# A change to a kernel

A Trainium2 kernel in raw Bass. Each change is traced through the code before it is run; then its result is given, and at the end why.

## The inputs

From the reference program:

~~~python
kernel_name = 'mk_gps_d1_gnn_r8_33d41a'
~~~

The reference program's inputs, by name, type and shape:

~~~text
x: float32 [6250, 256]
src: int32 [100000]
dst: int32 [100000]
L0_gnn_W: float32 [256, 256]
L0_mix_wq: float32 [256, 256]
L0_mix_bq: float32 [256]
L0_mix_wk: float32 [256, 256]
L0_mix_bk: float32 [256]
L0_mix_wv: float32 [256, 256]
L0_mix_bv: float32 [256]
L0_mix_wo: float32 [256, 256]
L0_mix_bo: float32 [256]
L0_ffn_Wr: float32 [256, 8]
L0_ffn_br: float32 [8]
L0_ffn_ln_g: float32 [8, 256]
L0_ffn_ln_b: float32 [8, 256]
L0_ffn_W1: float32 [8, 256, 1024]
L0_ffn_b1: float32 [8, 1024]
L0_ffn_W2: float32 [8, 1024, 256]
L0_ffn_b2: float32 [8, 256]
~~~

## The kernel

This version passes the check below. Parts that the changes do not touch are left out, as marked.

~~~python
import concourse.bass as bass
from concourse import mybir
from contextlib import ExitStack
F32, BF16, I32, I16 = mybir.dt.float32, mybir.dt.bfloat16, mybir.dt.int32, mybir.dt.int16
ALU = mybir.AluOpType
ACT = mybir.ActivationFunctionType
AX = mybir.AxisListType
P = 128
N_NODES = 6250
D = 256
KD = D // P
NT = -(-N_NODES // P)
LAST = N_NODES - (NT - 1) * P
N_EDGES = 100000
DEPTH = 32
LN_EPS = 1e-5
EC = 784
FULL = N_EDGES // P
REST = N_EDGES - FULL * P
TPARTS, TPART = 7, NT // 7
HB = EC // NT
GT = 2
GN = GT * P
NGR = -(-NT // GT)
NBK = NGR + 1
ROW = 4
SORTN = 864
GSTEPS = 9
NG = SORTN // (8 * GSTEPS)
GV = 8 * GSTEPS
GR = GV // ROW
RPC = P // ROW
CODE = 13
MASK = (1 << 2 * CODE) - 1
FLAG = 0x40000000
PAD = NGR * GN
UNROLL = 4
BATCHES = 4
NROWS = SORTN // ROW
ROWS_MAX = (N_EDGES + (ROW - 1) * NGR * P) // ROW
CHUNKS_MAX = (ROWS_MAX + (RPC - 1) * NGR) // RPC
STEPS = -(-CHUNKS_MAX // (BATCHES * UNROLL))
CHUNKS = STEPS * BATCHES * UNROLL
CG = 8
CPAD = CG * P
E = 8
TOPK = 2
H = 1024
KH = H // P
ST = (N_NODES * TOPK - E) // P + E
SLOTS = ST * P
LGROUPS = [range(a, b) for a, b in zip((0, 6, 16, 32), (6, 16, 32, NT))]
NPAIR = (NT + 1) // 2
PICKS = TOPK * NT
PC = 14
assert EC % NT == 0 and SORTN % (8 * GSTEPS) == 0 and NT % 4 == 1 and ST % 2 == 1
CT_DVE = 14
HG = 4
# ... lines 59 to 64 left out
class Chain:
    def __init__(self, eng, sem):
        self.eng, self.sem, self.count = eng, sem, 0
    def add(self, ins):
        self.count += 1
        return ins.then_inc(self.sem, 1)
    def sync(self):
        self.eng.wait_ge(self.sem, self.count)
    def link(self, ins):
        self.add(ins)
        self.sync()
def when(eng, tick, sem, value):
    if not isinstance(value, int):
        eng.wait_ge(sem, value)
        eng.sem_inc(tick, 1)
    elif value > 0:
        eng.wait_ge(sem, value)
def tiles(eng, body, slots=2):
    for t in range(slots):
        body(t, t)
    with eng.Fori(1, NT // slots) as i:
        for s in range(slots):
            body(i * slots + s, s)
    for t in range(NT // slots * slots, NT):
        body(t, t % slots)
def gps_layer(nc, x, src, dst, src_rest, dst_rest, gnn_w, wq, bq, wkv, bkv, wo, bo,
              wr, br, ln_gT, ln_bT, w1, b1, w2, b2, out):
    ctx = ExitStack()
    with ctx:
        def sb(name, words, dt=F32):
            return ctx.enter_context(nc.sbuf_tensor(name, [P, words], dt))
        def sem(name):
            return ctx.enter_context(nc.semaphore(name))
        def dram(name, shape, dt):
            return nc.dram_tensor(name, shape, dt, kind="Internal").ap()
        table = dram("table", [NT * P, D], F32)
        edge_rows = dram("edge_rows", [CPAD * RPC, ROW], I32)
        chunk_groups = dram("chunk_groups", [CPAD // UNROLL], I32)
        token_x = dram("token_x", [NT * P, D], F32)
        sums = dram("sums", [(NT + 1) * P, D], F32)
        gates = dram("gates", [(PICKS + 1) * P, 1], F32)
        slot_experts = dram("slot_experts", [P], I32)
        W1A = sb("W1A", E * KD * H)
        W2A = sb("W2A", E * KH * D)
        ACC = sb("ACC", (NT + 1) * D)
        CONST = sb("CONST", 4 * P)
        SMALL = sb("SMALL", 27 * 50)
        BIG = sb("BIG", 5650)
        S1, S2 = KD * NT * P, NT * D
        def piece(area, at, n, dt=F32):
            words = n if dt in (F32, I32) else (n + 1) // 2
            ap = area[:, at:at + words]
            return ap if dt == F32 else ap.bitcast(dt)
        def grid(area, at, a, b, dt=F32):
            return piece(area, at, a * b, dt).rearrange("p (a b) -> p a b", b=b)
        ident, iota, tri, ones = (CONST[:, k * P:(k + 1) * P] for k in range(4))
        acc = grid(ACC, 0, NT + 1, D)
        def small(k, n=NT, dt=F32):
            return piece(SMALL, 50 * k, n, dt)
        rstd, nmr, mask, dinv, junk = (small(k) for k in range(5))
# ... lines 125 to 128 left out
        sdeg, dinv2, var2 = small(7), small(8), small(0)
# ... lines 130 to 132 left out
        xr = grid(W2A, 0, NT, D)
# ... lines 134 to 155 left out
        zeros = W2A[:, S2 + 3528:S2 + 3528 + D]
# ... lines 157 to 162 left out
        NF = SORTN - EC
# ... lines 164 to 168 left out
        NH = P // DEPTH
        kv_ext = grid(W1A, S1 + 640, KD, P + NH)
        ksum = piece(W1A, S1 + 1152, KD)
        q_neg, q_exp, q_relu = (piece(W1A, S1 + 1200 + 256 * k, D) for k in range(3))
        mixed, mixedT = piece(W1A, S1 + 1968, D), grid(W1A, S1 + 2224, KD, P)
        q_den = piece(W1A, S1 + 2480, KD * NH)
        raw, src_u, dst_u, same = (piece(BIG, 1024 * k, CPAD, I32) for k in range(4))
        raw3 = grid(BIG, 0, CG, P, I32)
        lo_f, dst_f, same_f = piece(BIG, 1024, CPAD), piece(BIG, 2048, CPAD), piece(BIG, 3072, CPAD)
        G = [grid(BIG, UNROLL * D * s, UNROLL, D) for s in range(BATCHES)]
        dst_T, lo_neg = piece(W2A, S2, CHUNKS, I32), piece(W2A, S2 + CHUNKS, CHUNKS)
        OH = [grid(area, at, UNROLL, GN) for area, at in ((BIG, 4098), (W2A, S2 + 2 * CHUNKS))]
        group_row = W2A[0:1, S2 + 2976:S2 + 2976 + CPAD // UNROLL].bitcast(I32)
        iota2 = piece(W2A, S2 + 3232, GN)
        idx_s = [piece(W2A, S2 + 3784 + UNROLL * s, UNROLL, I32) for s in range(BATCHES)]
        NE = NT * E
        R0 = KD * H * 4 + E * D
        logits, pick0, pick1, both, tmp, rank, totals, runs = (grid(W1A, R0 + NE * k, NT, E) for k in range(8))
        xs2 = [grid(BIG, 512 * s, 2, D) for s in range(4)]
        x2T = [grid(BIG, 2048 + 512 * s, 2 * KD, P) for s in range(4)]
        wr_s, br_s = grid(BIG, 5448, KD, E), piece(BIG, 5464, E)
# ... lines 190 to 214 left out
        B = [ctx.enter_context(nc.psum_tensor(f"B{k}", [P, 512], F32)) for k in range(8)]
        tk_v, tk_a, tk_t, tk_g, tk_s = (sem(n) for n in ("tk_v", "tk_a", "tk_t", "tk_g", "tk_s"))
        dve_steps, act_steps, pool_steps = sem("dve_steps"), sem("act_steps"), sem("pool_steps")
# ... lines 218 to 234 left out
        sums_done = sem("sums_done")
        stage_ready, scat = sem("stage_ready"), [sem("scat0"), sem("scat1")]
        table_ready, table_out = sem("table_ready"), sem("table_out")
        wo_in, kvbd_ready = sem("wo_in"), sem("kvbd_ready")
        q_terms, q_ps, q_mixed, q_mixedT_ps, q_mixedT, q_out, q_added = (
            sem("q_terms"), sem("q_ps"), sem("q_mixed"), sem("q_mixedT_ps"), sem("q_mixedT"), sem("q_out"), sem("q_added"))
        raw_in, unpacked, unp_T, unp_out = sem("raw_in"), sem("unpacked"), sem("unp_T"), sem("unp_out")
        idx_ready, gath, onehot_ready, seg, added = (
            sem("idx_ready"), [[sem(f"gath{s}_{k}") for k in range(UNROLL // 2)] for s in range(BATCHES)], sem("onehot_ready"), sem("seg"), sem("added"))
        w1_in, w2_in, lnb_in, b2_in = [sem(f"w1_in{s}") for s in range(4)], sem("w2_in"), sem("lnb_in"), sem("b2_in")
        router_in, norm2_ready = sem("router_in"), sem("norm2_ready")
        x2T_ps, x2T_ready, logit_ps = sem("x2T_ps"), sem("x2T_ready"), sem("logit_ps")
        res_ready, pc_rows = sem("res_ready"), sem("pc_rows")
        pick_ready, gap_ready, gap_exp, ranks_ps, places_ready = (
            sem("pick_ready"), sem("gap_ready"), sem("gap_exp"), sem("ranks_ps"), sem("places_ready"))
# ... lines 250 to 260 left out
        def _(sp):
# ... lines 262 to 264 left out
            with nc.allow_non_contiguous_dma(reason="one edge per partition"):
                sp.dma_start(srcI[0:REST, FULL:FULL + 1], src_rest).then_inc(edges_in, 16)
                sp.dma_start(dstI[0:REST, FULL:FULL + 1], dst_rest).then_inc(edges_in, 16)
            sp.dma_start(bias_in3[:, 0:2 * D], bkv.to_broadcast([3, 2 * D])).then_inc(bias3_in, 16)
            sp.dma_start(bias_in3[:, 2 * D:3 * D], bo.to_broadcast([3, D])).then_inc(bias3_in, 16)
            sp.dma_start(xr[:, 0:NT - 1, :], x[0:(NT - 1) * P, :].rearrange("(t p) d -> p t d", p=P)).then_inc(x_in_s, 16)
            sp.dma_start(xr[0:LAST, NT - 1, :], x[(NT - 1) * P:N_NODES, :]).then_inc(x_in_s, 16)
            sp.dma_start(wkv_s, wkv.rearrange("(k p) n -> p k n", p=P)).then_inc(weights_in, 16)
            sp.dma_start(gw_s, gnn_w.rearrange("(k p) n -> p k n", p=P)).then_inc(weights_in, 16)
            sp.dma_start(wq_s, wq.rearrange("(k p) n -> p k n", p=P)).then_inc(weights_in, 16)
            sp.dma_start(bqc, bq).then_inc(weights_in, 16)
            sp.wait_ge(consts_ready, 1)
            sp.dma_start(edge_rows.rearrange("(p a) r -> p (a r)", p=P).rearrange("p (m z) -> p m z", z=D),
                         zeros.bitcast(I32).rearrange("p (m z) -> p m z", m=1).to_broadcast([P, CPAD * P // P // D, D])
                         ).then_inc(cleared_edges, 16)
            sp.dma_start(gates.rearrange("(c p) o -> c (p o)", p=P)[PICKS:PICKS + 1, :], zeros[0:1, 0:P]).then_inc(gates_out, 16)
            sp.wait_ge(cgroup_row, 1)
            sp.dma_start(chunk_groups.rearrange("(j p) -> j p", p=P // UNROLL), chunk_wI).then_inc(cgroup_out, 16)
            for k in range(TPARTS):
                sp.wait_ge(table_ready, k + 1)
                ts_ = slice(k * TPART, (k + 1) * TPART)
                sp.dma_start(table.rearrange("(t p) d -> p t d", p=P)[:, ts_, :], acc[:, ts_, :]).then_inc(table_out, 16)
            sp.dma_start(wo_s, wo.rearrange("(k p) n -> p k n", p=P)).then_inc(wo_in, 16)
            for s in range(2):
                sp.wait_ge(scat[s], 16 * GR * ((NG + 1 - s) // 2))
            sp.wait_ge(kv_done, NT)
            sp.wait_ge(cgroup_out, 16)
            sp.dma_start(raw3, edge_rows.rearrange("(j p a) r -> p j (a r)", p=P, a=RPC)).then_inc(raw_in, 16)
            sp.dma_start(group_row, chunk_groups.rearrange("(o n) -> o n", o=1)).then_inc(group_row_in, 16)
            sp.dma_start(wr_s, wr.rearrange("(k p) e -> p k e", p=P)).then_inc(router_in, 16)
            sp.dma_start(br_s, br.to_broadcast([P, E])).then_inc(router_in, 16)
            sp.wait_ge(q_added, NT)
            sp.dma_start(g_s, ln_gT.rearrange("(k p) e -> p k e", p=P)).then_inc(lnb_in, 16)
            sp.dma_start(b_s, ln_bT.rearrange("(k p) e -> p k e", p=P)).then_inc(lnb_in, 16)
            sp.dma_start(b1_s, b1).then_inc(lnb_in, 16)
            sp.dma_start(b2_all, b2.rearrange("e (o n) -> o (e n)", o=1).to_broadcast([P, E * D])).then_inc(b2_in, 16)
            sp.wait_ge(cleared_edges, 16)
            sp.wait_ge(added, BATCHES * STEPS * UNROLL)
            for j in range(NPAIR):
                n = min(2, NT - 2 * j)
# ... lines 305 to 315 left out
            def expert_of(t):
                return nc.sync.value_load(expert_row[0:1, bass.ds(t, 1)], min_val=0, max_val=E - 1)
            def load_w1(t, s):
                e = expert_of(t)
                when(sp, tk_s, hid_ps, t - 3)
                sp.dma_start(w1_buf[s], w1[bass.ds(e, 1), :, :].rearrange("o (k p) n -> p (o k) n", p=P)).then_inc(w1_in[s], 16)
# ... lines 322 to 324 left out
            sp.dma_start(gates[0:PICKS * P, :].rearrange("(c t p) o -> t c (p o)", c=TOPK, t=NT),
                         gates_T.rearrange("t (c p) -> t c p", c=TOPK)).then_inc(gates_out, 16)
            sp.wait_ge(res_ready, 1)
            sp.dma_start(sums.rearrange("(t p) d -> p t d", p=P), acc).then_inc(sums_set, 16)
            with sp.Fori(1, ST // 4) as i:
                for s in range(4):
# ... lines 331 to 338 left out
        def _(pool):
# ... lines 340 to 383 left out
            def scatter_group(g, s):
                when(pool, tk_g, stage_ready, g + 1)
                for j in range(GR):
                    pool.indirect_dma_start(edge_rows, bass.IndirectOffsetOnAxis(ap=row_at[s][:, j:j + 1], axis=0),
                                            stage_raw[s][:, ROW * j:ROW * (j + 1)], None).then_inc(scat[s], 16)
            with pool.Fori(0, NG // 2) as i:
                for s in range(2):
                    scatter_group(i * 2 + s, s)
            pool.wait_ge(table_out, 16 * TPARTS)
            def gather_batch(n, h):
                when(pool, tk_g, idx_ready, n + 1)
                for u in range(UNROLL):
                    if u % 2 == 0:
                        when(pool, tk_g, seg, (n - BATCHES) * UNROLL + u + 2)
                    pool.indirect_dma_start(G[h][:, u, :], None, table,
                                            bass.IndirectOffsetOnAxis(ap=idx_s[h][:, u:u + 1], axis=0)).then_inc(gath[h][u // 2], 16)
            for h in range(BATCHES):
                gather_batch(h, h)
            with pool.Fori(1, STEPS) as i:
                for h in range(BATCHES):
                    gather_batch(i * BATCHES + h, h)
            for s in range(4):
                pool.wait_ge(xs_out[s], 16 * ((NPAIR + 3 - s) // 4))
            def gather_x(t):
                if t >= 4:
                    pool.wait_ge(xsT_ps, t - 3)
                pool.indirect_dma_start(x_in[t % 4], None, token_x,
                                        bass.IndirectOffsetOnAxis(ap=slot_token[:, t:t + 1], axis=0)).then_inc(xs_in[t % 4], 16)
            def gather_gate(t):
                pool.indirect_dma_start(slot_gate[:, t:t + 1], None, gates,
                                        bass.IndirectOffsetOnAxis(ap=slot_pick[:, t:t + 1], axis=0)).then_inc(gate_in[t % 4], 16)
            def scatter_y(t):
                pool.wait_ge(y_ready, t + 1)
                if t >= 1:
                    pool.wait_ge(y_sent[(t - 1) % 2], 16 * ((t + 1) // 2))
                pool.indirect_dma_start(sums, bass.IndirectOffsetOnAxis(ap=slot_row[:, t:t + 1], axis=0),
                                        y_out[t % 2], None, compute_op=ALU.add).then_inc(y_sent[t % 2], 16)
            pool.wait_ge(slots_ready, 1)
            for t in range(4):
# ... lines 423 to 436 left out
        def _(dve):
            ch = Chain(dve, dve_steps)
            def tt(o, a, b, op):
                return dve.tensor_tensor(o, a, b, op)
            def ts(o, a, s1, op0, s2=None, op1=ALU.bypass):
                return dve.tensor_scalar(o, a, s1, s2, op0, op1)
            def scan(o, a):
                return dve.tensor_tensor_scan(o, ones[:, 0:a.shape[1]], a, 0.0, ALU.mult, ALU.add)
# ... lines 445 to 523 left out
            def onehots(t, s):
                when(dve, tk_v, oh_free, t - 1)
                lo = lo_of[:, bass.ds(t * HB, HB)].unsqueeze(1).to_broadcast([P, P, HB])
                hi = hi_of[:, bass.ds(t * HB, HB)].unsqueeze(1).to_broadcast([P, NT, HB])
                tt(oh_lo[s], digits, lo, ALU.is_equal)
                tt(oh_hi[s], digits[:, 0:NT, :], hi, ALU.is_equal).then_inc(oh_ready, 1)
# ... lines 530 to 606 left out
            def divide(t):
                when(dve, tk_v, q_ps, t + 1)
                when(dve, tk_v, q_mixedT_ps, t)
                res = B[5][:, :].rearrange("p (g n) -> p g n", g=KD)
                den = q_den.rearrange("p (g h) -> p g h", g=KD)
                ts(den, res[:, :, P:P + NH], 1e-6, ALU.add)
                dve.drain()
                dve.reciprocal(q_den, q_den)
                dve.drain()
                tt(mixed.rearrange("p (g h d) -> p g h d", g=KD, h=NH), res[:, :, 0:P].rearrange("p g (h d) -> p g h d", h=NH),
                   den.unsqueeze(3).to_broadcast([P, KD, NH, DEPTH]), ALU.mult).then_inc(q_mixed, 1)
            def add_attention(t):
                dve.drain()
                when(dve, tk_v, q_out, t + 1)
                a = acc[:, bass.ds(t, 1), :].rearrange("p o d -> p (o d)")
                dve.scalar_tensor_tensor(out=a, in0=B[7][:, 0:D], scalar=sdeg[:, bass.ds(t, 1)], in1=a,
                                         op0=ALU.mult, op1=ALU.add).then_inc(q_added, 1)
            def add_inputs(t):
                dve.drain()
                a = acc[:, bass.ds(t, 1), :].rearrange("p o d -> p (o d)")
                xt = xr[:, bass.ds(t, 1), :].rearrange("p o d -> p (o d)")
                dve.scalar_tensor_tensor(out=a, in0=xt, scalar=sdeg[:, bass.ds(t, 1)], in1=a, op0=ALU.mult, op1=ALU.add)
            dve.wait_ge(raw_in, 16)
            ch.add(ts(src_u, raw, CODE, ALU.logical_shift_right))
            ch.add(ts(dst_u, raw, (1 << CODE) - 1, ALU.bitwise_and))
            ch.sync()
            ch.link(tt(same_f, src_u, dst_u, ALU.is_equal))
            ch.add(ts(dst_f, dst_u, float(NT * P - 1), ALU.min))
            ch.link(ts(raw, src_u, GN - 1, ALU.bitwise_and))
            ch.link(dve.scalar_tensor_tensor(out=lo_f, in0=same_f, scalar=float(2 * GN), in1=raw, op0=ALU.mult, op1=ALU.add))
            dve.sem_inc(unpacked, 1)
            for k in range(4):
                dve.wait_ge(unp_T, k + 1)
                n = min(512, CHUNKS - 512 * (k % 2))
                to = (dst_T, lo_neg)[k // 2][:, 512 * (k % 2):512 * (k % 2) + n]
                ch.add(dve.tensor_copy(to, B[k][:, 0:n]) if k < 2 else ts(to, B[k][:, 0:n], -1.0, ALU.mult))
            ch.sync()
            dve.sem_inc(unp_out, 1)
            dve.wait_ge(group_row_in, 16)
            def groups_of(n):
                return nc.vector.value_load(group_row[0:1, bass.ds(n, 1)], min_val=0, max_val=(1 << 5 * UNROLL) - 1)
            def add_sums(n):
                word = groups_of(n)
                for u in range(UNROLL):
                    g = ((word >> 5 * u) & 31).with_bounds(max_val=NGR - 1)
                    at = g * (GT * D)
                    dve.compute_val(at)
                    dve.drain()
                    when(dve, tk_v, seg, n * UNROLL + u + 1)
                    a = ACC[:, bass.ds(at, GT * D)]
                    tt(a, a, B[u][:, :], ALU.add).then_inc(added, 1)
            def add_step(i):
                add_sums(i * BATCHES)
                if not isinstance(i, int) or i < NT:
                    divide(i)
                add_sums(i * BATCHES + 1)
                if not isinstance(i, int) or i > 0:
                    add_attention(i - 1)
                add_sums(i * BATCHES + 2)
                if not isinstance(i, int) or i < NT:
                    add_inputs(i)
                add_sums(i * BATCHES + 3)
            def add_batches(i):
                for h in range(BATCHES):
                    add_sums(i * BATCHES + h)
            dve.wait_ge(table_out, 16 * TPARTS)
            add_step(0)
            with dve.Fori(1, NT) as i:
                add_step(i)
            add_step(NT)
            add_batches(NT + 1)
            with dve.Fori(NT + 2, STEPS) as i:
# ... lines 679 to 681 left out
            def statistics(g):
                for t in g:
                    dve.bn_stats(stats2[:, t:t + 1, :], acc[:, t:t + 1, :])
                dve.drain()
# ... lines 686 to 703 left out
            def scales(k, g):
                part = slice(g.start, g.stop)
                dve.wait_ge(std_out, k + 3)
                dve.reciprocal(rstd2[:, part], stat_root[:, 0, part])
                dve.drain()
                tt(rstd2[:, part], rstd2[:, part], dinv[:, part], ALU.mult)
                dve.drain()
                dve.scalar_tensor_tensor(out=nmr2[:, part], in0=small(18)[:, part], scalar=-0.5, in1=rstd2[:, part],
                                         op0=ALU.mult, op1=ALU.mult)
                dve.drain()
                dve.sem_inc(norm2_ready, 1)
# ... lines 715 to 796 left out
            def slot_digits(g, s):
                def cols(a, rows):
                    return a[:, bass.ds(g * PC, PC)].unsqueeze(1).to_broadcast([P, rows, PC])
                when(dve, tk_v, pc_used, g - 1)
                tt(pc_at[s], pc_digits, cols(slot_at, P), ALU.is_equal)
                tt(pc_tile[s], pc_digits[:, 0:ST, :], cols(slot_tile, ST), ALU.is_equal)
                dve.drain()
                dve.sem_inc(pc_ready, 1)
                tt(pc_tokens[s][:, 0:ST, :], pc_tile[s], cols(pick_col, ST), ALU.mult)
                dve.drain()
                dve.sem_inc(pc_ready, 1)
# ... lines 808 to 835 left out
            def expert_of(t):
                return nc.vector.value_load(expert_row[0:1, bass.ds(t, 1)], min_val=0, max_val=E - 1)
            def inputs(t, s):
                e = expert_of(t)
                when(dve, tk_v, xsT_ps, t + 1)
                when(dve, tk_v, hid_ps, t - 1)
                for k in range(KD):
                    last = ts(x_inT[s][:, k, :], B[6][:, s * D + k * P:s * D + (k + 1) * P], g_s[:, k, bass.ds(e, 1)], ALU.mult,
                              b_s[:, k, bass.ds(e, 1)], ALU.add)
                last.then_inc(xsT_ready, 1)
            def outputs(t, s):
                e = expert_of(t)
                when(dve, tk_v, y_ps, t + 1)
                tt(y_plain, B[7][:, 0:D], b2_all[:, bass.ds(e * D, D)], ALU.add).then_inc(y_free, 1)
                dve.drain()
                when(dve, tk_v, gate_in[s], (t - s) * 4 + 16)
                when(dve, tk_v, y_sent[s % 2], (t - s % 2) * 8)
                ts(y_out[s % 2], y_plain, slot_gate[:, bass.ds(t, 1)], ALU.mult).then_inc(y_ready, 1)
                dve.drain()
            def step(t, s):
                if not isinstance(t, int) or t + 2 < ST:
                    inputs(t + 2, s % 2)
                outputs(t, s)
# ... lines 859 to 871 left out
        def _(act):
            ch = Chain(act, act_steps)
            def cp(o, i, fn=ACT.Copy, **kw):
                return nc.scalar.activation(o, i, fn, **kw)
# ... lines 876 to 881 left out
            act.wait_ge(std_in, 1)
            cp(col[12][:, 0:NT], col[10][:, 0:NT], ACT.Sqrt).then_inc(std_out, 1)
            act.wait_ge(norm_ready, 1)
            act.wait_ge(weights_in, 64)
            def normalize(t, s):
                when(act, tk_a, t_ready, t - 1)
                xt = xr[:, bass.ds(t, 1), :].rearrange("p o d -> p (o d)")
                cp(xn[s], xt, ACT.Identity, scale=rstd[:, bass.ds(t, 1)], bias=nmr[:, bass.ds(t, 1)]).then_inc(xn_ready, 1)
            def transposed(t, s):
                when(act, tk_a, t_ready, t + 1)
                when(act, tk_a, hq_ready, t - 1)
                cp(xnT[s], B[0][:, s * D:(s + 1) * D].rearrange("p (g n) -> p g n", g=KD)).then_inc(xnT_ready, 1)
            def keys_values(t):
                when(act, tk_a, kv_ready, t + 1)
# ... lines 896 to 906 left out
            def features_queries(t):
                when(act, tk_a, hq_ready, t + 1)
                cp(acc[:, bass.ds(t, 1), :].rearrange("p o d -> p (o d)"), B[2][:, 0:D])
                for g in range(KD):
                    last = cp(q_all[:, g, bass.ds(t * P, P)], B[2][:, D + g * P:D + (g + 1) * P], ACT.Identity,
                              bias=bqc[:, g:g + 1])
                last.then_inc(proj_out, 1)
            def project(t, s):
                normalize(t + 1, 1 - s)
                keys_values(t)
                transposed(t + 1, 1 - s)
                features_queries(t)
# ... lines 919 to 927 left out
            act.wait_ge(std_in, 2)
            cp(col[12][:, 0:NT], col[9][:, 0:NT], ACT.Sqrt).then_inc(std_out, 1)
            act.wait_ge(wo_in, 16)
            def query_terms(t, part):
                qt = q_all[:, :, bass.ds(t * P, P)]
                g3 = lambda a: a.rearrange("p (g n) -> p g n", g=KD)
                if part == 0:
                    when(act, tk_a, q_ps, t)
                    cp(g3(q_neg), qt, ACT.Relu, scale=-1.0)
                elif part == 1:
                    cp(g3(q_relu), qt, ACT.Relu)
                else:
                    act.drain()
                    cp(q_exp, q_neg, ACT.Exp, scale=-1.0).then_inc(q_terms, 1)
            def transposed_mix(t):
                when(act, tk_a, q_mixedT_ps, t + 1)
                when(act, tk_a, q_out, t)
                cp(mixedT, B[4][:, 0:D].rearrange("p (g n) -> p g n", g=KD)).then_inc(q_mixedT, 1)
            def indices(n, h):
                for half in gath[h]:
                    when(act, tk_a, half, (n - h) * (32 // BATCHES))
                act.copy(idx_s[h], dst_T[:, bass.ds(n * UNROLL, UNROLL)]).then_inc(idx_ready, 1)
            def onehots(n, h):
                when(act, tk_a, seg, (n - 1) * UNROLL)
                for u in range(UNROLL):
                    cp(OH[h % 2][:, u, :], iota2, ACT.Abs, bias=lo_neg[:, bass.ds(n * UNROLL + u, 1)])
                act.drain()
                cp(OH[h % 2], OH[h % 2], ACT.Relu, scale=-1.0, bias=ones[:, 0:1]).then_inc(onehot_ready, 1)
            def index_step(i):
                for h in range(BATCHES):
                    if h == 3 and (not isinstance(i, int) or i > 0):
                        transposed_mix(i - 1)
                    indices(i * BATCHES + h + 1, (h + 1) % BATCHES)
                    if h < 3 and (not isinstance(i, int) or i < NT):
                        query_terms(i, h)
                    onehots(i * BATCHES + h, h)
            act.wait_ge(unp_out, 1)
            indices(0, 0)
            index_step(0)
            with act.Fori(1, NT) as i:
                index_step(i)
            index_step(NT)
            with act.Fori(NT + 1, STEPS - 1) as i:
                for h in range(BATCHES):
                    indices(i * BATCHES + h + 1, (h + 1) % BATCHES)
                    onehots(i * BATCHES + h, h)
            for h in range(BATCHES):
                if h < BATCHES - 1:
                    indices((STEPS - 1) * BATCHES + h + 1, h + 1)
                onehots((STEPS - 1) * BATCHES + h, h)
            def transposed_x2(j):
                n = min(2, NT - 2 * j)
                act.wait_ge(x2T_ps, j + 1)
                if j >= 4:
                    act.wait_ge(logit_ps, 2 * (j - 4) + 2)
                cp(x2T[j % 4][:, 0:n * KD, :], B[j % 4][:, 0:n * D].rearrange("p (g n) -> p g n", n=P)).then_inc(x2T_ready, 1)
            def roots(k):
                part = slice(LGROUPS[k].start, LGROUPS[k].stop)
                act.wait_ge(std_in, k + 3)
                cp(stat_root[:, :, part], stat_in[:, :, part], ACT.Sqrt).then_inc(std_out, 1)
            roots(0)
            for k, g in enumerate(LGROUPS):
# ... lines 990 to 997 left out
                    if t % 2 == 1 and t >= 3:
                        transposed_x2(t // 2 - 1)
                    if t == g.stop - 3 and k + 1 < len(LGROUPS):
                        roots(k + 1)
            transposed_x2(NPAIR - 2)
            transposed_x2(NPAIR - 1)
            act.wait_ge(gap_ready, 1)
            cp(gate1, col[11][:, 0:NT], ACT.Exp).then_inc(gap_exp, 1)
            for g in range(PICKS // PC):
                act.wait_ge(pc_ready, 2 * g + 1)
                if g >= 2:
                    act.wait_ge(pc_used, g - 1)
                cp(pc_tokens[g % 2][:, ST:2 * ST, :], pc_tile[g % 2], scale=row_1).then_inc(pc_rows, 1)
            for t in range(NT):
                last = cp(acc[:, t, :], acc[:, t, :], scale=dinv[:, t:t + 1])
            last.then_inc(res_ready, 1)
            act.wait_ge(lnb_in, 48)
            act.wait_ge(slot_e_in, 16)
            def expert(t, s):
                e = nc.scalar.value_load(expert_row[0:1, bass.ds(t, 1)], min_val=0, max_val=E - 1)
                when(act, tk_a, hid_ps, t + 1)
                when(act, tk_a, y_ps, t - 1)
                for c in range(KH):
                    last = cp(hidT[s][:, c, :], B[2 * s + c // 4][:, c % 4 * P:(c % 4 + 1) * P], ACT.Gelu,
                              bias=b1_s[:, bass.ds(e * KH + c, 1)])
                last.then_inc(hid_ready, 1)
# ... lines 1024 to 1031 left out
        def _(pe):
# ... lines 1033 to 1035 left out
            mm(B[6][:, 0:NBK], tri, col[2][:, 0:NBK], start=True, stop=True)
            mm(B[6][:, 64:64 + NBK], ones, col[2][:, 0:NBK], start=True, stop=True).then_inc(prefix_ready, 1)
            pe.wait_ge(bias3_ready, 1)
            pe.wait_ge(weights_in, 64)
# ... lines 1040 to 1043 left out
            def transpose_x(t, s):
                when(pe, tk_t, xn_ready, t + 1)
                when(pe, tk_t, xnT_ready, t - 1)
                for k in range(KD):
                    last = nc.tensor.transpose(B[0][:, s * D + k * P:s * D + (k + 1) * P], xn[s][:, k * P:(k + 1) * P], ident)
                last.then_inc(t_ready, 1)
            def keys_values(t, s):
                when(pe, tk_t, xnT_ready, t + 1)
                when(pe, tk_t, kvfm_ready, t)
                mm(B[1][:, :], ones_b, bias3[:, 0:2 * D], start=True, stop=False)
                for k in range(KD):
                    last = mm(B[1][:, :], xnT[s][:, k, :], wkv_s[:, k, :], start=False, stop=k == KD - 1)
                last.then_inc(kv_ready, 1)
            def features_queries(t, s):
                when(pe, tk_t, proj_out, t)
                for k in range(KD):
                    mm(B[2][:, 0:D], xnT[s][:, k, :], gw_s[:, k, :], start=k == 0, stop=k == KD - 1)
                for g in range(KD):
                    for k in range(KD):
                        last = mm(B[2][:, D + g * P:D + (g + 1) * P], wq_s[:, k, g * P:(g + 1) * P], xnT[s][:, k, :],
                                  start=k == 0, stop=k == KD - 1)
                last.then_inc(hq_ready, 1)
            def sum_kv(t):
                when(pe, tk_t, kvfm_ready, t + 1)
                for g in range(KD):
                    for kk in (kb, kc):
                        last = mm(B[3 + g][:, 0:P + 1], kk[:, g * P:(g + 1) * P], vbuf[:, g, :], start=False, stop=False)
                last.then_inc(kv_done, 1)
            def project(t, s):
                keys_values(t, s)
                features_queries(t, s)
                if not isinstance(t, int) or t + 1 < NT:
                    transpose_x(t + 1, 1 - s)
                sum_kv(t)
                if not isinstance(t, int) or t >= HG:
                    histogram(t - HG, s)
            def histogram(t, s):
                when(pe, tk_t, oh_ready, t + 1)
                for b in range(HB):
                    last = mm(B[5][:, 0:NT], oh_lo[s][:, :, b], oh_hi[s][:, :, b], start=False, stop=False)
                last.then_inc(oh_free, 1)
# ... lines 1085 to 1092 left out
                histogram(t, t % 2)
            mm(B[3][:, 0:P + 1], zeros[:, 0:P], zeros[:, 0:P + 1], start=False, stop=True)
            mm(B[4][:, 0:P + 1], zeros[:, 0:P], zeros[:, 0:P + 1], start=False, stop=True)
            mm(B[5][:, 0:NT], zb[:, 0:P], zb[:, 0:NT], start=False, stop=True).then_inc(sums_done, 1)
            pe.wait_ge(cgroup_ready, 1)
            nc.tensor.transpose(B[6][0:CG, 128:256], col[10][:, 0:CG], ident).then_inc(cgroup_T, 1)
            pe.wait_ge(unpacked, 1)
            for k in range(4):
                f = (dst_f, lo_f)[k // 2]
                for j in range(4):
                    c = (k % 2) * 4 + j
                    last = nc.tensor.transpose(B[k][:, j * P:(j + 1) * P], f[:, c * P:(c + 1) * P], ident)
                last.then_inc(unp_T, 1)
            pe.wait_ge(unp_out, 1)
            pe.wait_ge(kvbd_ready, 1)
            pe.wait_ge(wo_in, 16)
            def query_products(t):
                when(pe, tk_t, q_terms, t + 1)
                for g in range(KD):
                    for k, term in enumerate((q_exp, q_relu)):
                        last = mm(B[5][:, g * D:g * D + P + NH], term[:, g * P:(g + 1) * P], kv_ext[:, g, :],
                                  start=k == 0, stop=k == 1)
                last.then_inc(q_ps, 1)
            def transpose_mix(t):
                when(pe, tk_t, q_mixed, t + 1)
                for g in range(KD):
                    last = nc.tensor.transpose(B[4][:, g * P:(g + 1) * P], mixed[:, g * P:(g + 1) * P], ident)
                last.then_inc(q_mixedT_ps, 1)
            def mix_out(t):
                when(pe, tk_t, q_mixedT, t + 1)
                when(pe, tk_t, q_added, t)
                mm(B[7][:, 0:D], ones_b, bias3[:, 2 * D:3 * D], start=True, stop=False)
                for g in range(KD):
                    last = mm(B[7][:, 0:D], mixedT[:, g, :], wo_s[:, g, :], start=False, stop=g == KD - 1)
                last.then_inc(q_out, 1)
            def sum_chunks(n, h):
                when(pe, tk_t, onehot_ready, n + 1)
                for u in range(UNROLL):
                    when(pe, tk_t, added, (n - 1) * UNROLL + u + 1)
                    if u % 2 == 0:
                        when(pe, tk_t, gath[h][u // 2], (n - h) * (32 // BATCHES) + 32)
                    for k in range(GT):
                        last = mm(B[u][:, k * D:(k + 1) * D], OH[h % 2][:, u, k * P:(k + 1) * P], G[h][:, u, :],
                                  start=True, stop=True)
                    last.then_inc(seg, 1)
            def sum_step(i):
                attend = not isinstance(i, int) or i < NT
                sum_chunks(i * BATCHES, 0)
                if attend:
                    query_products(i)
                sum_chunks(i * BATCHES + 1, 1)
                if not isinstance(i, int) or i > 0:
                    mix_out(i - 1)
                sum_chunks(i * BATCHES + 2, 2)
                if attend:
                    transpose_mix(i)
                sum_chunks(i * BATCHES + 3, 3)
# ... lines 1150 to 1157 left out
            def transpose_x2(j):
                n = min(2, NT - 2 * j)
                pe.wait_ge(xs_ready, 2 * j + n)
                if j >= 4:
                    pe.wait_ge(x2T_ready, j - 3)
                for k in range(n * KD):
                    last = nc.tensor.transpose(B[j % 4][:, k * P:(k + 1) * P], xs2[j % 4][:, k // KD, k % KD * P:(k % KD + 1) * P], ident)
                last.then_inc(x2T_ps, 1)
            def router_product(j):
                pe.wait_ge(x2T_ready, j + 1)
                for t in range(2 * j, min(2 * j + 2, NT)):
                    for k in range(KD):
                        last = mm(B[4][:, t * E:(t + 1) * E], x2T[j % 4][:, t % 2 * KD + k, :], wr_s[:, k, :],
                                  start=k == 0, stop=k == KD - 1)
                    last.then_inc(logit_ps, 1)
# ... lines 1173 to 1179 left out
            mm(B[2][:, 0:NE], tri, flat, start=True, stop=True)
            mm(B[3][:, 0:NE], ones, flat, start=True, stop=True).then_inc(ranks_ps, 1)
            pe.wait_ge(zero_ready, 1)
            mm(B[5][:, 0:2 * ST], zero_row[:, 0:P], zero_row[:, 0:2 * ST], start=True, stop=False)
            for g in range(PICKS // PC):
# ... lines 1185 to 1188 left out
                last.then_inc(pc_used, 1)
            mm(B[5][:, 0:2 * ST], zero_row[:, 0:P], zero_row[:, 0:2 * ST], start=False, stop=True).then_inc(tokens_ps, 1)
            pe.wait_ge(gates_ready, 1)
            for c, gate in enumerate((gate0, gate1)):
# ... lines 1193 to 1196 left out
            def expert_of(t):
                return nc.tensor.value_load(expert_row[0:1, bass.ds(t, 1)], min_val=0, max_val=E - 1)
            def inputs(t, s):
                when(pe, tk_t, xs_in[s], (t - s) * 4 + 16)
                when(pe, tk_t, xsT_ready, t - 1)
                for k in range(KD):
                    last = nc.tensor.transpose(B[6][:, s % 2 * D + k * P:s % 2 * D + (k + 1) * P],
                                               x_in[s][:, k * P:(k + 1) * P], ident)
                last.then_inc(xsT_ps, 1)
            def first_product(t, s4):
                s = s4 % 2
                when(pe, tk_t, xsT_ready, t + 1)
                when(pe, tk_t, w1_in[s4], (t - s4) * 4 + 16)
                when(pe, tk_t, hid_ready, t - 1)
                for c in range(KH):
                    for k in range(KD):
                        last = mm(B[2 * s + c // 4][:, c % 4 * P:(c % 4 + 1) * P], w1_buf[s4][:, k, c * P:(c + 1) * P],
                                  x_inT[s][:, k, :], start=k == 0, stop=k == KD - 1)
                last.then_inc(hid_ps, 1)
            def second_product(t, s):
                e = expert_of(t)
                when(pe, tk_t, y_free, t)
                when(pe, tk_t, hid_ready, t + 1)
                for k in range(KH):
                    last = mm(B[7][:, 0:D], hidT[s][:, k, :], W2A[:, bass.ds(e * (KH * D) + k * D, D)],
                              start=k == 0, stop=k == KH - 1)
                last.then_inc(y_ps, 1)
            def step(t, s):
                if not isinstance(t, int) or t + 1 < ST:
                    first_product(t + 1, (s + 1) % 4)
                if not isinstance(t, int) or t + 2 < ST:
                    inputs(t + 2, (s + 2) % 4)
                second_product(t, s % 2)
# ... lines 1230 to 1239 left out
def kernel(x, src, dst, L0_gnn_W, L0_mix_wq, L0_mix_bq, L0_mix_wk, L0_mix_bk, L0_mix_wv, L0_mix_bv, L0_mix_wo,
# ... lines 1241 to 1258 left out
    args = [nc.dram_tensor(k, a.shape, mybir.dt.from_np(a.dtype), kind="ExternalInput").ap() for k, a in arrays.items()]
    out = nc.dram_tensor("out_dram", (N_NODES, D), F32, kind="ExternalOutput").ap()
# ... lines 1261 to 1264 left out
~~~

## The check

Each version is built for the chip and then run in the instruction-level simulator with its race detector on. The run must end, and the outputs must be finite and agree with the reference within bounds. A version can fail by a data race, a semaphore race, a deadlock, NaN or inf, wrong values, a read of memory that it has not written, or a refusal by the build. The simulator fills memory that was never written with NaN and refuses most reads of bytes that still belong to an earlier tile.

## Change 1, to the kernel above

~~~diff
--- before.py
+++ after.py
@@ -97,7 +97,7 @@
             return ctx.enter_context(nc.semaphore(name))
         def dram(name, shape, dt):
             return nc.dram_tensor(name, shape, dt, kind="Internal").ap()
-        table = dram("table", [NT * P, D], F32)
+        table = dram("table", [(NT + 2) * P, D], F32)
         edge_rows = dram("edge_rows", [CPAD * RPC, ROW], I32)
         chunk_groups = dram("chunk_groups", [CPAD // UNROLL], I32)
         token_x = dram("token_x", [NT * P, D], F32)
@@ -172,15 +172,14 @@
         q_neg, q_exp, q_relu = (piece(W1A, S1 + 1200 + 256 * k, D) for k in range(3))
         mixed, mixedT = piece(W1A, S1 + 1968, D), grid(W1A, S1 + 2224, KD, P)
         q_den = piece(W1A, S1 + 2480, KD * NH)
-        raw, src_u, dst_u, same = (piece(BIG, 1024 * k, CPAD, I32) for k in range(4))
+        raw, dst_f, dst_u = piece(BIG, 0, CPAD, I32), piece(BIG, 1024, CPAD), piece(BIG, 2048, CPAD, I32)
         raw3 = grid(BIG, 0, CG, P, I32)
-        lo_f, dst_f, same_f = piece(BIG, 1024, CPAD), piece(BIG, 2048, CPAD), piece(BIG, 3072, CPAD)
+        src_u, lo_f = piece(BIG, 4098, CPAD, I32), piece(W2A, S2 + 2 * CHUNKS, CPAD)
         G = [grid(BIG, UNROLL * D * s, UNROLL, D) for s in range(BATCHES)]
         dst_T, lo_neg = piece(W2A, S2, CHUNKS, I32), piece(W2A, S2 + CHUNKS, CHUNKS)
         OH = [grid(area, at, UNROLL, GN) for area, at in ((BIG, 4098), (W2A, S2 + 2 * CHUNKS))]
         group_row = W2A[0:1, S2 + 2976:S2 + 2976 + CPAD // UNROLL].bitcast(I32)
         iota2 = piece(W2A, S2 + 3232, GN)
-        idx_s = [piece(W2A, S2 + 3784 + UNROLL * s, UNROLL, I32) for s in range(BATCHES)]
         NE = NT * E
         R0 = KD * H * 4 + E * D
         logits, pick0, pick1, both, tmp, rank, totals, runs = (grid(W1A, R0 + NE * k, NT, E) for k in range(8))
@@ -238,9 +237,9 @@
         wo_in, kvbd_ready = sem("wo_in"), sem("kvbd_ready")
         q_terms, q_ps, q_mixed, q_mixedT_ps, q_mixedT, q_out, q_added = (
             sem("q_terms"), sem("q_ps"), sem("q_mixed"), sem("q_mixedT_ps"), sem("q_mixedT"), sem("q_out"), sem("q_added"))
-        raw_in, unpacked, unp_T, unp_out = sem("raw_in"), sem("unpacked"), sem("unp_T"), sem("unp_out")
-        idx_ready, gath, onehot_ready, seg, added = (
-            sem("idx_ready"), [[sem(f"gath{s}_{k}") for k in range(UNROLL // 2)] for s in range(BATCHES)], sem("onehot_ready"), sem("seg"), sem("added"))
+        raw_in, unpacked, unp_T, unp_out, dst_known = sem("raw_in"), sem("unpacked"), sem("unp_T"), sem("unp_out"), sem("dst_known")
+        gath, onehot_ready, seg, added = (
+            [[sem(f"gath{s}_{k}") for k in range(UNROLL // 2)] for s in range(BATCHES)], sem("onehot_ready"), sem("seg"), sem("added"))
         w1_in, w2_in, lnb_in, b2_in = [sem(f"w1_in{s}") for s in range(4)], sem("w2_in"), sem("lnb_in"), sem("b2_in")
         router_in, norm2_ready = sem("router_in"), sem("norm2_ready")
         x2T_ps, x2T_ready, logit_ps = sem("x2T_ps"), sem("x2T_ready"), sem("logit_ps")
@@ -278,12 +277,14 @@
                          zeros.bitcast(I32).rearrange("p (m z) -> p m z", m=1).to_broadcast([P, CPAD * P // P // D, D])
                          ).then_inc(cleared_edges, 16)
             sp.dma_start(gates.rearrange("(c p) o -> c (p o)", p=P)[PICKS:PICKS + 1, :], zeros[0:1, 0:P]).then_inc(gates_out, 16)
+            sp.dma_start(table[NT * P:(NT + 2) * P, :].rearrange("(a p) d -> p a d", p=P), zeros.unsqueeze(1).to_broadcast([P, 2, D])
+                         ).then_inc(table_out, 16)
             sp.wait_ge(cgroup_row, 1)
             sp.dma_start(chunk_groups.rearrange("(j p) -> j p", p=P // UNROLL), chunk_wI).then_inc(cgroup_out, 16)
             for k in range(TPARTS):
                 sp.wait_ge(table_ready, k + 1)
                 ts_ = slice(k * TPART, (k + 1) * TPART)
-                sp.dma_start(table.rearrange("(t p) d -> p t d", p=P)[:, ts_, :], acc[:, ts_, :]).then_inc(table_out, 16)
+                sp.dma_start(table[0:NT * P, :].rearrange("(t p) d -> p t d", p=P)[:, ts_, :], acc[:, ts_, :]).then_inc(table_out, 16)
             sp.dma_start(wo_s, wo.rearrange("(k p) n -> p k n", p=P)).then_inc(wo_in, 16)
             for s in range(2):
                 sp.wait_ge(scat[s], 16 * GR * ((NG + 1 - s) // 2))
@@ -389,19 +390,14 @@
             with pool.Fori(0, NG // 2) as i:
                 for s in range(2):
                     scatter_group(i * 2 + s, s)
-            pool.wait_ge(table_out, 16 * TPARTS)
-            def gather_batch(n, h):
-                when(pool, tk_g, idx_ready, n + 1)
-                for u in range(UNROLL):
-                    if u % 2 == 0:
-                        when(pool, tk_g, seg, (n - BATCHES) * UNROLL + u + 2)
-                    pool.indirect_dma_start(G[h][:, u, :], None, table,
-                                            bass.IndirectOffsetOnAxis(ap=idx_s[h][:, u:u + 1], axis=0)).then_inc(gath[h][u // 2], 16)
-            for h in range(BATCHES):
-                gather_batch(h, h)
-            with pool.Fori(1, STEPS) as i:
-                for h in range(BATCHES):
-                    gather_batch(i * BATCHES + h, h)
+            pool.wait_ge(table_out, 16 * (TPARTS + 1))
+            pool.wait_ge(dst_known, 1)
+            for c in range(CHUNKS):
+                h, u = c // UNROLL % BATCHES, c % UNROLL
+                if u % 2 == 0 and c >= BATCHES * UNROLL:
+                    pool.wait_ge(seg, c - BATCHES * UNROLL + 2)
+                pool.indirect_dma_start(G[h][:, u, :], None, table,
+                                        bass.IndirectOffsetOnAxis(ap=dst_T[:, c:c + 1], axis=0)).then_inc(gath[h][u // 2], 16)
             for s in range(4):
                 pool.wait_ge(xs_out[s], 16 * ((NPAIR + 3 - s) // 4))
             def gather_x(t):
@@ -621,25 +617,26 @@
                 a = acc[:, bass.ds(t, 1), :].rearrange("p o d -> p (o d)")
                 dve.scalar_tensor_tensor(out=a, in0=B[7][:, 0:D], scalar=sdeg[:, bass.ds(t, 1)], in1=a,
                                          op0=ALU.mult, op1=ALU.add).then_inc(q_added, 1)
-            def add_inputs(t):
-                dve.drain()
-                a = acc[:, bass.ds(t, 1), :].rearrange("p o d -> p (o d)")
-                xt = xr[:, bass.ds(t, 1), :].rearrange("p o d -> p (o d)")
-                dve.scalar_tensor_tensor(out=a, in0=xt, scalar=sdeg[:, bass.ds(t, 1)], in1=a, op0=ALU.mult, op1=ALU.add)
             dve.wait_ge(raw_in, 16)
-            ch.add(ts(src_u, raw, CODE, ALU.logical_shift_right))
-            ch.add(ts(dst_u, raw, (1 << CODE) - 1, ALU.bitwise_and))
-            ch.sync()
-            ch.link(tt(same_f, src_u, dst_u, ALU.is_equal))
-            ch.add(ts(dst_f, dst_u, float(NT * P - 1), ALU.min))
-            ch.link(ts(raw, src_u, GN - 1, ALU.bitwise_and))
-            ch.link(dve.scalar_tensor_tensor(out=lo_f, in0=same_f, scalar=float(2 * GN), in1=raw, op0=ALU.mult, op1=ALU.add))
+            ch.link(ts(dst_u, raw, (1 << CODE) - 1, ALU.bitwise_and))
+            ch.link(dve.tensor_copy(dst_f, dst_u))
             dve.sem_inc(unpacked, 1)
-            for k in range(4):
+            ch.link(ts(src_u, raw, CODE, ALU.logical_shift_right))
+            ch.link(tt(lo_f, src_u, dst_u, ALU.is_equal))
+            def unpacked_half(k):
                 dve.wait_ge(unp_T, k + 1)
                 n = min(512, CHUNKS - 512 * (k % 2))
                 to = (dst_T, lo_neg)[k // 2][:, 512 * (k % 2):512 * (k % 2) + n]
                 ch.add(dve.tensor_copy(to, B[k][:, 0:n]) if k < 2 else ts(to, B[k][:, 0:n], -1.0, ALU.mult))
+            unpacked_half(0)
+            unpacked_half(1)
+            ch.sync()
+            dve.sem_inc(dst_known, 1)
+            ch.link(ts(src_u, src_u, GN - 1, ALU.bitwise_and))
+            ch.link(dve.scalar_tensor_tensor(out=lo_f, in0=lo_f, scalar=float(2 * GN), in1=src_u, op0=ALU.mult, op1=ALU.add))
+            dve.sem_inc(unpacked, 1)
+            unpacked_half(2)
+            unpacked_half(3)
             ch.sync()
             dve.sem_inc(unp_out, 1)
             dve.wait_ge(group_row_in, 16)
@@ -663,13 +660,11 @@
                 if not isinstance(i, int) or i > 0:
                     add_attention(i - 1)
                 add_sums(i * BATCHES + 2)
-                if not isinstance(i, int) or i < NT:
-                    add_inputs(i)
                 add_sums(i * BATCHES + 3)
             def add_batches(i):
                 for h in range(BATCHES):
                     add_sums(i * BATCHES + h)
-            dve.wait_ge(table_out, 16 * TPARTS)
+            dve.wait_ge(table_out, 16 * (TPARTS + 1))
             add_step(0)
             with dve.Fori(1, NT) as i:
                 add_step(i)
@@ -943,10 +938,6 @@
                 when(act, tk_a, q_mixedT_ps, t + 1)
                 when(act, tk_a, q_out, t)
                 cp(mixedT, B[4][:, 0:D].rearrange("p (g n) -> p g n", g=KD)).then_inc(q_mixedT, 1)
-            def indices(n, h):
-                for half in gath[h]:
-                    when(act, tk_a, half, (n - h) * (32 // BATCHES))
-                act.copy(idx_s[h], dst_T[:, bass.ds(n * UNROLL, UNROLL)]).then_inc(idx_ready, 1)
             def onehots(n, h):
                 when(act, tk_a, seg, (n - 1) * UNROLL)
                 for u in range(UNROLL):
@@ -957,24 +948,17 @@
                 for h in range(BATCHES):
                     if h == 3 and (not isinstance(i, int) or i > 0):
                         transposed_mix(i - 1)
-                    indices(i * BATCHES + h + 1, (h + 1) % BATCHES)
                     if h < 3 and (not isinstance(i, int) or i < NT):
                         query_terms(i, h)
                     onehots(i * BATCHES + h, h)
             act.wait_ge(unp_out, 1)
-            indices(0, 0)
             index_step(0)
             with act.Fori(1, NT) as i:
                 index_step(i)
             index_step(NT)
-            with act.Fori(NT + 1, STEPS - 1) as i:
+            with act.Fori(NT + 1, STEPS) as i:
                 for h in range(BATCHES):
-                    indices(i * BATCHES + h + 1, (h + 1) % BATCHES)
                     onehots(i * BATCHES + h, h)
-            for h in range(BATCHES):
-                if h < BATCHES - 1:
-                    indices((STEPS - 1) * BATCHES + h + 1, h + 1)
-                onehots((STEPS - 1) * BATCHES + h, h)
             def transposed_x2(j):
                 n = min(2, NT - 2 * j)
                 act.wait_ge(x2T_ps, j + 1)
@@ -1001,6 +985,9 @@
                         roots(k + 1)
             transposed_x2(NPAIR - 2)
             transposed_x2(NPAIR - 1)
+            for t in range(NT):
+                last = cp(acc[:, t, :], acc[:, t, :], scale=dinv[:, t:t + 1])
+            last.then_inc(res_ready, 1)
             act.wait_ge(gap_ready, 1)
             cp(gate1, col[11][:, 0:NT], ACT.Exp).then_inc(gap_exp, 1)
             for g in range(PICKS // PC):
@@ -1008,9 +995,6 @@
                 if g >= 2:
                     act.wait_ge(pc_used, g - 1)
                 cp(pc_tokens[g % 2][:, ST:2 * ST, :], pc_tile[g % 2], scale=row_1).then_inc(pc_rows, 1)
-            for t in range(NT):
-                last = cp(acc[:, t, :], acc[:, t, :], scale=dinv[:, t:t + 1])
-            last.then_inc(res_ready, 1)
             act.wait_ge(lnb_in, 48)
             act.wait_ge(slot_e_in, 16)
             def expert(t, s):
@@ -1096,8 +1080,8 @@
             mm(B[5][:, 0:NT], zb[:, 0:P], zb[:, 0:NT], start=False, stop=True).then_inc(sums_done, 1)
             pe.wait_ge(cgroup_ready, 1)
             nc.tensor.transpose(B[6][0:CG, 128:256], col[10][:, 0:CG], ident).then_inc(cgroup_T, 1)
-            pe.wait_ge(unpacked, 1)
             for k in range(4):
+                pe.wait_ge(unpacked, k // 2 + 1)
                 f = (dst_f, lo_f)[k // 2]
                 for j in range(4):
                     c = (k % 2) * 4 + j
@@ -1122,6 +1106,7 @@
                 when(pe, tk_t, q_mixedT, t + 1)
                 when(pe, tk_t, q_added, t)
                 mm(B[7][:, 0:D], ones_b, bias3[:, 2 * D:3 * D], start=True, stop=False)
+                mm(B[7][:, 0:D], ident, xr[:, bass.ds(t, 1), :].rearrange("p o d -> p (o d)"), start=False, stop=False)
                 for g in range(KD):
                     last = mm(B[7][:, 0:D], mixedT[:, g, :], wo_s[:, g, :], start=False, stop=g == KD - 1)
                 last.then_inc(q_out, 1)
~~~

### Trace

1. The hunks, in diff order.
- `table` grows from NT*P = 6272 to 6528 DRAM rows.
- `raw`, `dst_f`, `dst_u` sit at BIG 0, 1024, 2048. `src_u` moves to BIG 4098 and `lo_f` to W2A S2+1760. `same`, `same_f`, `idx_s` go.
- Semaphore `dst_known` arrives and `idx_ready` goes.
- SP gains a zero DMA to table rows 6272..6527, adding 16 to `table_out`; the part stores index `table[0:NT * P, :]`.
- Pool unrolls 880 gathers that take offsets straight from `dst_T`; its `table_out` wait becomes 128.
- DVE loses `add_inputs`, and its unpacking splits into two halves; its `table_out` wait becomes 128.
- ACT loses `indices`; its last Fori runs to STEPS; the acc scaling moves ahead of `gap_ready`.
- PE waits on `unpacked` in two stages, and adds `xr` to B[7] through `ident`.

2. Constants. NT = 49 and NGR = 25. ROWS_MAX = 109600/4 = 27400, CHUNKS_MAX = 28175//32 = 880, STEPS = 55, CHUNKS = 880. S2 = 12544 and CPAD = 1024.

3. Zero DMA. The destination view is [128, 2, 256] and the source `zeros.unsqueeze(1).to_broadcast([P, 2, D])` has the same shape. `zeros` spans W2A S2+3528..3784 and SP has already passed `consts_ready`. Eight DMAs now make 128 on `table_out`. Can a partial count mislead a waiter? Both printed waiters ask for `16 * (TPARTS + 1)`, the full total, so no mixture of partial increments can satisfy them.

4. Index range. The old clamp `float(NT * P - 1)` is gone, so a decoded dst may exceed 6271. PAD = 25*256 = 6400, which is below 6528 and lies in the zeroed rows. Rows of `edge_rows` never scattered decode as 0/0, hence index 0, with lo = 512 outside `iota2`. The filler codes themselves are made in left-out lines; printed constants bound the pad at 6400. Gathered pad rows are finite zeros, so a zero one-hot times them stays zero.

5. Unpacking on DVE. `ch.link` on `dst_u` and then on `dst_f` completes before `unpacked` reaches 1. The shift into `src_u` and the compare into `lo_f` are linked too. PE transposes `dst_f` into B[0] and B[1]; DVE waits `unp_T` 1 and 2, copies, runs `ch.sync()` and raises `dst_known`. Then `src_u` is masked in place and `lo_f` is formed in place, each linked, and `unpacked` becomes 2. PE writes B[2] and B[3]; DVE waits 3 and 4, synchronizes and raises `unp_out`. The int32 compare, in-place mask and fp32 output use SBUF operands on the same partitions. Exact in-place operands do not raise the partial-overlap problem that the Trainium skill's VectorE page describes for two-port modes.

6. Can early gathers overwrite live unpacking data? They start at `dst_known`, before `unp_out`. G[0] covers BIG 0..1024 (`raw`): its two readers were linked. G[1] covers `dst_f`: both PE transposes were awaited through `unp_T` 2. G[2] covers `dst_u`: the compare was linked before. G[3] covers 3072..4096, now unused. `src_u` at 4098..5122 lies beyond G[3]'s end at 4096. No live buffer is hit.

7. `src_u` shares OH[0], and `lo_f` shares OH[1] at W2A S2+1760..2784, below `group_row` at S2+2976. ACT writes OH only after `act.wait_ge(unp_out, 1)`, which follows `unp_T` 4 and so every PE read of `lo_f`. Earlier owners of these words are in left-out lines. What is printed is that `raw_in` follows the scatters, `kv_done` at 49 and all `table_ready` parts. No printed reader remains.

8. Gather loop. c = 0..15 need no seg wait. c = 16 waits seg 2, which is old (n-4)*4+u+2 for n=4, u=0; c = 18 waits 4. Middle: c = 440 waits 426. Last even chunk: c = 878 waits 864, so G[3] u = 2 and 3 of the previous lap are consumed. `gath[h][k]` gains 32 per batch; PE waits 32 for batch h and 64 for batch h+4. Could a later lap's increment meet the earlier wait, now that ACT's wait on `gath` is gone? Pool issues u=0 of batch n+4 only after seg shows chunk 1 of batch n done, and that matmul came after PE's own wait on that half. For k=1 the seg wait covers chunk 3. The DMA page of the Trainium skill warns that where in-flight DMAs share a semaphore, one DMA's early increments can fill the count for another; here 32 is the full count of the two gathers that share each `gath[h][k]`.

9. `dst_T` is written once and read by Pool after `dst_known`. It is int32, a one-column offset like `slot_token[:, t:t + 1]`, and no rotating index slot remains to be overwritten.

10. ACT loops. `index_step(0)`, Fori 1..48, `index_step(49)`, Fori 50..54 cover batches 0..219 once each. `onehots(n, h)` waits seg (n-1)*4, which frees the slot used by n-2. The Abs-to-Relu drain remains, as does the drain before `q_exp`. Deleting `indices` removes dependencies only: Pool waits on seg, PE on `gath`, `onehot_ready` and `added`, and no new cycle appears.

11. PE addition. `mm(B[7], ident, xr[t])` yields xr[t] and sits between the starting bias matmul and the final `mixedT` one. `add_attention` then computes acc += sdeg*(attention + x), the same sum as the removed `add_inputs`. For i=1..49, tiles 0..48 are all covered. It follows `q_added` t, so B[7] is free. x's arrival is ordered through `norm_ready`, `xn_ready` and PE.

12. Identity multiplication spreads NaN across partitions, and tile 48 loads only `xr[0:LAST, ...]`, 106 rows. Are rows 106..127 finite? The fill is in unseen lines. `normalize` reads all 128 partitions of the same tile, and its results feed `sum_kv`, which sums over partitions; an affine step cannot turn NaN finite, so the passing kernel's finite sums imply a finite pad. xr ends at word 12544 = S2, so `dst_T` and OH[1] do not touch it. W2A's expert weights also cover OH[1] and therefore cannot load safely before the chunk phase ends.

13. DVE neighbours. Without `add_inputs`, each `add_sums` still executes `dve.drain()` before its add, and `add_attention` drains first. Consecutive read-modify-writes of acc remain separated.

14. Moved acc scaling. `transposed_x2(NPAIR - 1)` waits `x2T_ps` 25, which PE posts only after `xs_ready` reaches 49, so every normalized tile has been formed from acc; its statistics came earlier still. ACT then scales, and its last instruction raises `res_ready`. SP's copy to `sums` waits on it. `dinv` is already consumed by `scales`. No printed later reader wants the unscaled acc.

15. Weighing. The riskiest access is the gather into G before `unp_out`; `unp_T` 2 followed by `ch.sync()` ahead of `dst_known` closes it. The identity matmul on the partial tile is second, closed by the existing partition sum. Unseen aliases at the two relocated buffers leave some doubt. The forecast is that the version passes.

Verdict before the run: it passes the check (chance of passing: 84 in 100).

### Result

The version passed the check. It also gave the right result on a Trainium2 chip.

## Why change 1 passed

A near version failed with a data race:

~~~text
RaceCondition: Single-core race (core 0)
WRITE(BIG) without proper synchronization with prior op WRITE(BIG) which is DVE instruction #494, but this WRITE is only synchronized with DVE instructions through #493. The current op is SDMA packets on SWDGE queue 0 (qPoolDynamic) engines 0,1,2,3,4,5,6,7,8,9,10,11,12,13,14,15 (#216 on engine 0).
[cut]
~~~

From that version to this one:

~~~diff
--- before.py
+++ after.py
@@ -173,7 +173,7 @@
         mixed, mixedT = piece(W1A, S1 + 1968, D), grid(W1A, S1 + 2224, KD, P)
         q_den = piece(W1A, S1 + 2480, KD * NH)
-        raw, src_u, dst_u, same = (piece(BIG, 1024 * k, CPAD, I32) for k in range(4))
+        raw, dst_f, dst_u = piece(BIG, 0, CPAD, I32), piece(BIG, 1024, CPAD), piece(BIG, 2048, CPAD, I32)
         raw3 = grid(BIG, 0, CG, P, I32)
-        lo_f, dst_f, same_f = piece(BIG, 1024, CPAD), piece(BIG, 2048, CPAD), piece(BIG, 3072, CPAD)
+        src_u, lo_f = piece(BIG, 4098, CPAD, I32), piece(W2A, S2 + 2 * CHUNKS, CPAD)
         G = [grid(BIG, UNROLL * D * s, UNROLL, D) for s in range(BATCHES)]
         dst_T, lo_neg = piece(W2A, S2, CHUNKS, I32), piece(W2A, S2 + CHUNKS, CHUNKS)
@@ -278,5 +278,6 @@
                          ).then_inc(cleared_edges, 16)
             sp.dma_start(gates.rearrange("(c p) o -> c (p o)", p=P)[PICKS:PICKS + 1, :], zeros[0:1, 0:P]).then_inc(gates_out, 16)
-            sp.dma_start(table[(NT + 1) * P:(NT + 2) * P, :], zeros).then_inc(table_out, 16)
+            sp.dma_start(table[NT * P:(NT + 2) * P, :].rearrange("(a p) d -> p a d", p=P), zeros.unsqueeze(1).to_broadcast([P, 2, D])
+                         ).then_inc(table_out, 16)
             sp.wait_ge(cgroup_row, 1)
             sp.dma_start(chunk_groups.rearrange("(j p) -> j p", p=P // UNROLL), chunk_wI).then_inc(cgroup_out, 16)
@@ -622,5 +623,5 @@
             dve.sem_inc(unpacked, 1)
             ch.link(ts(src_u, raw, CODE, ALU.logical_shift_right))
-            ch.add(tt(same_f, src_u, dst_u, ALU.is_equal))
+            ch.link(tt(lo_f, src_u, dst_u, ALU.is_equal))
             def unpacked_half(k):
                 dve.wait_ge(unp_T, k + 1)
@@ -632,6 +633,6 @@
             ch.sync()
             dve.sem_inc(dst_known, 1)
-            ch.link(ts(raw, src_u, GN - 1, ALU.bitwise_and))
-            ch.link(dve.scalar_tensor_tensor(out=lo_f, in0=same_f, scalar=float(2 * GN), in1=raw, op0=ALU.mult, op1=ALU.add))
+            ch.link(ts(src_u, src_u, GN - 1, ALU.bitwise_and))
+            ch.link(dve.scalar_tensor_tensor(out=lo_f, in0=lo_f, scalar=float(2 * GN), in1=src_u, op0=ALU.mult, op1=ALU.add))
             dve.sem_inc(unpacked, 1)
             unpacked_half(2)
~~~

The easiest place to break is the early gathers. Pool passes `pool.wait_ge(dst_known, 1)` and writes `G` over BIG 0 to 4096 while DVE is still finishing the second unpacking half. After `dve.sem_inc(dst_known, 1)`, DVE still reads and writes `src_u` and `lo_f`, and nothing orders those accesses with Pool. They stay safe by address: `src_u, lo_f = piece(BIG, 4098, CPAD, I32), piece(W2A, S2 + 2 * CHUNKS, CPAD)` puts both outside every `G`. What does lie under `G` is finished: `raw` and `dst_u` by linked instructions, `dst_f` by `unp_T` 2.

The near version raised `dst_known` at the same point. It then ran `ch.link(ts(raw, src_u, GN - 1, ALU.bitwise_and))` and wrote `lo_f`, with `raw` at BIG 0 (`G[0]`) and `lo_f` at BIG 1024 (`G[1]`). Those two instructions also still read `src_u` at BIG 1024 and `same_f` at BIG 3072 (`G[3]`). The message reports a gather's WRITE(BIG) ordered with DVE only through #493, not #494. Likely #494 is that write of `raw`; the message does not name it.

The rule comes from the code and the message: a semaphore covers only what completed before its increment, so a buffer read or written later, with nothing else ordering that access with the waiter, must not overlap what the waiter writes.

The trace in hindsight. Step 6 decided it: it set the four `G` ranges against each unpacking buffer and found `src_u` beyond BIG 4096; step 7 placed `lo_f` in W2A. Step 15 misstates the closing line: "`unp_T` 2 followed by `ch.sync()` ahead of `dst_known` closes it". The same `ch.sync()` and increment stand in the near version, which raced; the relocation of `src_u` and `lo_f` is also needed, and so is the mask that now writes `src_u` in place instead of `raw`, which stays under `G[0]`. The other recounted numbers hold (880 chunks, 128 on `table_out`, waits 426 and 864). Steps 4 (filler codes), 7 (earlier owners of the relocated words) and 12 (finite pad rows, `keys_values`) rested partly on left-out lines; the simulator pass settles those for the check, and the correct chip result agrees.

To carry over. When a consumer is released earlier so that its DMAs overlap the producer's remaining work, list every buffer the producer reads or writes after the increment with nothing else ordering that access with the consumer, and check by address that none lies under the consumer's destinations.
